# A change to a kernel

A Trainium2 kernel in raw Bass. Each change is traced through the code before it is run; then its result is given, and at the end why.

## The inputs

From the reference program:

~~~python
kernel_name = 'mk_adj_resnorm_d4_adj_r2_af9d91'
~~~

The reference program's inputs, by name, type and shape:

~~~text
x: float32 [64, 128, 128]
adj: float32 [64, 128, 128]
L0_gnn_W_rel: float32 [128, 128]
L0_gnn_b_rel: float32 [128]
L0_gnn_W_root: float32 [128, 128]
L0_gnn_ln_gamma: float32 [128]
L0_gnn_ln_beta: float32 [128]
L1_gnn_w_se: float32 [3, 128]
L1_gnn_b_se: float32 [3]
L1_gnn_conv1_w: float32 [128, 128, 1]
L1_gnn_bn1_g: float32 [128]
L1_gnn_bn1_b: float32 [128]
L1_gnn_bn1_m: float32 [128]
L1_gnn_bn1_v: float32 [128]
L1_gnn_conv2_w: float32 [128, 128, 17]
L1_gnn_bn2_g: float32 [128]
L1_gnn_bn2_b: float32 [128]
L1_gnn_bn2_m: float32 [128]
L1_gnn_bn2_v: float32 [128]
L1_gnn_w_msg: float32 [128, 128]
L1_gnn_b_msg: float32 [128]
L1_gnn_w_ih: float32 [384, 256]
L1_gnn_b_ih: float32 [384]
L1_gnn_w_hh: float32 [384, 128]
L1_gnn_b_hh: float32 [384]
L2_gnn_W0: float32 [256, 128]
L2_gnn_b0: float32 [256]
L2_gnn_W1: float32 [128, 256]
L2_gnn_b1: float32 [128]
L3_gnn_eps: float32 [1]
L3_gnn_W1: float32 [128, 256]
L3_gnn_b1: float32 [256]
L3_gnn_W2: float32 [256, 128]
L3_gnn_b2: float32 [128]
~~~

## The kernel

This version passes the check below. Parts that the changes do not touch are left out, as marked.

~~~python
from contextlib import ExitStack
import numpy as np
import concourse.bass as bass
from concourse import mybir
F32 = mybir.dt.float32
U32 = mybir.dt.uint32
ALU = mybir.AluOpType
ACT = mybir.ActivationFunctionType
X = mybir.AxisListType.X
B, N, D = 64, 128, 128
LEAF = 16
NL = N // LEAF
LQ = NL // 2
LEVELS = (32, 64, 128)
PANELS = ((0, 2), (2, 4)) + tuple((b0, 8) for b0 in range(6, N - 2, 8))
TILES = 4
SWEEPS = 40
GROUPS, STAGES = 4, 10
TURNS = ((0,), (1,), (2, 3))
FG = 16
ROOT_ITERS = 8
GB = 16
EPS = 2.0 ** -24
ROWS = ("w_keep", "w_new", "e_keep", "e_new", "pole", "weight", "z")
PLANES = (["ident", "iota", "above", "own", f"cut{LEVELS[0]}"] + [f"block{s}" for s in LEVELS]
          + [f"{n}{s}" for s in LEVELS for n in ("diag", "super")] + [f"upper{s}" for s in range(7)])
def planes():
    r, c = np.arange(N)[:, None], np.arange(N)[None, :]
    out = {"ident": r == c, "iota": c + 0 * r, "above": c > r, "own": r // 2 % 4 == c}
    for s in LEVELS:
        out[f"block{s}"] = r // s == c // s
        out[f"diag{s}"], out[f"super{s}"] = c == r % s, c == r % s - 1
        out[f"cut{s}"] = c == (r // s) * s + s // 2 - 1 + (r % s >= s // 2)
    for s in range(7):
        h = 1 << s
        out[f"upper{s}"] = (r // (2 * h) == c // (2 * h)) & (r % (2 * h) < h) & (c % (2 * h) >= h)
    return np.stack([out[n] for n in PLANES], 1).astype(np.float32)
def leaf_consts():
    i = np.arange(LEAF)
    eye = np.eye(LEAF, dtype=np.float32)
    row = np.concatenate([i, i - 100, eye.ravel(), eye[::-1].ravel()]).astype(np.float32)
    return np.broadcast_to(row, (128, row.size)).copy()
class Steps:
    def __init__(self, eng, sem):
        self.eng, self.sem, self.n = eng, sem, 0
    def __call__(self, ins):
        self.n += 1
        ins.then_inc(self.sem, 1)
        self.eng.wait_ge(self.sem, self.n)
        return ins
    def go(self, ins):
        self.n += 1
        ins.then_inc(self.sem, 1)
        return self.n
    def after(self, count):
        self.eng.wait_ge(self.sem, count)
    def rewind(self):
        self.eng.sem_clear(self.sem)
        self.n = 0
def graph_net(nc, args, outs):
    ctx = ExitStack()
    with ctx:
        def sb(name, shape, dt=F32):
            return ctx.enter_context(nc.sbuf_tensor(name, shape, dt))
        def sem(name):
            return ctx.enter_context(nc.semaphore(name))
        def scratch(name, shape):
            return nc.dram_tensor(name, shape, F32, kind="Internal").ap()
        pairs_dram = scratch("pairs_dram", (N, 2, B, N))
        turn_dram = scratch("turn_dram", (B, N, N))
        lap_dram = scratch("lap_dram", (B, N, N))
        tri_dram = scratch("tri_dram", (2, B, N))
        leaf_d_dram = scratch("leaf_d_dram", (B, N))
# ... lines 74 to 77 left out
        plane = sb("plane", [N, len(PLANES), N])
        big_a = sb("big_a", [128, N * N])
        big_b = sb("big_b", [128, N * N])
        small = sb("small", [128, 64])
        psum = ctx.enter_context(nc.psum_tensor("psum", [128, 8, 512], F32))
        pl = {n: plane[:, i, :] for i, n in enumerate(PLANES)}
        ident = pl["ident"]
        def over(ap, count, axis=1):
            ap = ap.unsqueeze(axis)
            shape = list(ap.shape)
            shape[axis] = count
            return ap.broadcast_to(shape)
        adj_g = big_b[0:B, :].rearrange("g (i j) -> g i j", i=N)
        lap_g = big_a[0:B, :].rearrange("g (i j) -> g i j", i=N)
        iota_g = pl["iota"][0:B, :]
        HALF = N // 2
        PAIRS = 2 * 8
        AW = N + PAIRS
        SLOTS = B if TILES == 1 else 128
        SPAN, OWNED, MW = 128 // TILES, B // TILES, SLOTS // TILES
        a_at = 0
        def carve(*shape):
            nonlocal a_at
            size = int(np.prod(shape))
            flat = big_a[:, a_at:a_at + size]
            a_at += size
            names = " ".join("abcd"[:len(shape)])
            return flat.rearrange(f"p ({names}) -> p {names}", **dict(zip("abcd", shape)))
        anode = carve(B, AW)
        past = carve(N, PAIRS)
        terms = carve(N, 4 + PAIRS)
        PER = 16 // TILES
        carve(AW)
        v_masked = carve(TILES, PER * (MW + 8))
        w_rows = sb("w_rows", [128, 4, N])
        scan_part = sb("dot_parts", [128, PAIRS, 4])
        VR = 8
        v_rows = big_b[:, 0:VR * N].rearrange("p (k n) -> p k n", n=N)
        tri_h = sb("tri", [128, 3, N])
        tau_h = tri_h[:, 2, :]
        gvec_h = sb("gvec", [128, 7, N])
        gs_h = sb("gs", [128, 40])
        tri_g = sb("tri_g", [B, 3, N]) if TILES > 1 else tri_h[0:B]
        tri, tau_all, gvec, gs = tri_g[:, 0:2], tri_g[:, 2], gvec_h[0:B], gs_h[0:B]
        deg = sb("deg", [B, N])
        disq = sb("disq", [B, N])
        tau_k = sb("tau_k", [N, B])
        leafc = sb("leafc", [128, 2 * LEAF + 2 * LEAF * LEAF])
        lane_at = 0
        def lane(*shape):
            nonlocal lane_at
            size = int(np.prod(shape))
            flat = big_b[:, lane_at:lane_at + size]
            lane_at += size
            names = " ".join("abcd"[:len(shape)])
            return flat.rearrange(f"p ({names}) -> p {names}", **dict(zip("abcd", shape)))
        RUNS = LQ * LEAF
        l_arr = lane(3, LQ, LEAF)
# ... lines 136 to 148 left out
        l_keep = sb("l_keep", [128, RUNS])
        vt = sb("vt", [N, B, N])
        left, right = vt[:, 0:16, :], vt[:, 16:32, :]
        cols = sb("cols", [N, 8, B])
        g_d = sb("g_d", [B, N])
# ... lines 154 to 163 left out
        consts_in = sem("consts_in")
        adj_g_in = sem("adj_g_in")
        vstep = sem("vector_step")
        vloop = sem("vector_loop_step")
        root_wanted = sem("root_wanted")
        root_ready = sem("root_ready")
        tri_ready = sem("tri_ready")
# ... lines 171 to 174 left out
        vt_cleared = sem("vt_cleared")
        leaves_in = sem("leaves_in")
        all_sem = {}
        def S(name):
            if name not in all_sem:
                all_sem[name] = sem(name)
            return all_sem[name]
        block = ctx.enter_context(nc.Block())
        A = args
        g1 = lambda i: gs[:, i:i + 1]
        update_bank = lambda c, s: s + 4 - 4 * (c % 2)
        def v_laplacian(v, st):
            v.wait_ge(adj_g_in, 16)
            v.wait_ge(consts_in, 32)
            st(v.tensor_reduce(deg[:, :], adj_g, X, ALU.add))
            v.tensor_copy(disq[:, :], deg[:, :]).then_inc(root_wanted, 1)
            v.wait_ge(root_ready, 1)
            st(v.reciprocal(disq[:, :], disq[:, :]))
            diag = big_b[0:B, ::N + 1]
            st(v.tensor_tensor(diag, diag, deg[:, :], ALU.subtract))
            st(v.tensor_tensor(adj_g, adj_g, over(disq[:, :], N, 2), ALU.mult))
            st(v.tensor_tensor(adj_g, adj_g, over(disq[:, :], N, 1), ALU.mult))
            st(v.tensor_tensor(lap_g, adj_g, adj_g.rearrange("g i j -> g j i"), ALU.add))
            st(v.tensor_scalar(adj_g, lap_g, -0.5, None, ALU.mult))
            v.sem_inc(S("lap_ready"), 1)
        def v_tridiagonal(v, st, lp):
            st(v.memset(tri_h[:, :, :], 0.0))
            st(v.memset(w_rows[:, :, :], 0.0))
            st(v.memset(gs_h[:, 0:1], 1e-30))
            v.sem_inc(S("tri_started"), 1)
            h1 = lambda i: gs_h[0:SLOTS, i:i + 1]
            s2x, s2, rt, nz, nnz, nz1, t1, t0, be, db, b1, tau, pv, a2, half_tau2, neg_tau, bs = (h1(i) for i in range(1, 18))
            vec = lambda i: gvec_h[0:SLOTS, i, :]
            col, stale, base, red, scaled, coef, junk = (vec(i) for i in range(7))
            own = pl["own"][0:SLOTS, 0:4]
            V = v_rows[0:SLOTS]
            P, T = past[0:SLOTS], terms[0:SLOTS]
            d_, e_, tau_ = (tri_h[0:SLOTS, i, :] for i in range(3))
            v.wait_ge(S("lap_stored"), 16)
            st(v.memset(v_rows[:, :, :], 0.0))
            st(v.memset(v_rows[:, 0, 1:2], 1.0))
            v.sem_inc(S("rows_zero"), 1)
            def reflect(k, j):
                x = slice(k + 2, N)
                al = col[:, k + 1:k + 2]
                n_x = lp.go(v.tensor_tensor_reduce(junk[:, x], col[:, x], col[:, x], 1.0, 0.0, ALU.mult, ALU.add, s2x))
                lp.go(v.tensor_copy(d_[:, k:k + 1], col[:, k:k + 1]))
                if j > 0:
                    lp.go(v.tensor_copy(P[:, k + 1:, 2 * j - 1], w_rows[0:SLOTS, (k - 1) % 4, k + 1:]))
                lp.after(n_x)
                v.scalar_tensor_tensor(s2, al, al, s2x, ALU.mult, ALU.add).then_inc(root_wanted, 1)
                lp.go(v.tensor_scalar(nz, s2x, 0.0, None, ALU.is_gt))
                n_t = lp.go(v.tensor_scalar(t1, al, 0.0, -1.0, ALU.is_ge, ALU.mult))
# ... lines 228 to 232 left out
                v.wait_ge(root_ready, k + 2)
                lp(v.reciprocal(t0, rt))
                lp(v.scalar_tensor_tensor(t0, s2, t0, rt, ALU.mult, ALU.add))
                lp(v.scalar_tensor_tensor(t0, t0, t1, al, ALU.mult, ALU.subtract))
                n_b = lp.go(v.scalar_tensor_tensor(b1, t0, nnz, nz1, ALU.mult, ALU.add))
                n_e = lp.go(v.scalar_tensor_tensor(be, t0, nz, al, ALU.mult, ALU.add))
                lp.go(v.tensor_tensor(db, t0, nz, ALU.mult))
                lp.after(n_b)
                n_b = lp.go(v.reciprocal(b1, b1))
                lp.after(n_e)
                n_e = lp.go(v.scalar_tensor_tensor(bs, be, 0.0, be, ALU.is_equal, ALU.add))
                lp.after(n_b)
                v.tensor_scalar(V[:, k % VR, x], col[:, x], b1, None, ALU.mult).then_inc(S("v_row"), 1)
                lp.after(n_e)
                n_e = lp.go(v.reciprocal(bs, bs))
                lp.go(v.tensor_copy(e_[:, k:k + 1], be))
                lp.after(n_e)
# ... lines 250 to 253 left out
            def advance(k, u, size):
                j, w = u, N - k - 1
                live = slice(k + 1, N)
                vk = V[:, k % VR, live]
                many = 2 * j
                if u < size - 1:
# ... lines 260 to 266 left out
                    if j:
                        lp(v.tensor_tensor(base[:, live], base[:, live], stale_col, ALU.add))
                    else:
                        lp(v.tensor_copy(base[:, live], stale_col))
                if k >= VR - 1:
# ... lines 272 to 281 left out
                if j:
                    dots = y[:, :, w:].rearrange("p r d -> p d r")
                    n_d = lp.go(v.tensor_tensor(part[:, 0:many, :], dots, over(own, many, 1), ALU.mult))
                n_y = lp.go(v.tensor_tensor(T[:, live, 0:4], y[:, :, 0:w].rearrange("p r n -> p n r"), over(own, w, 1), ALU.mult))
                if j:
# ... lines 287 to 339 left out
        def v_leaves(v, st, lp):
# ... lines 341 to 380 left out
            GAM, Y, R, P, R_INV, P_INV = range(6)
# ... lines 382 to 388 left out
            G = kept(GAM)
# ... lines 390 to 493 left out
            def sweep(group, u):
# ... lines 495 to 512 left out
                lp(v.scalar_tensor_tensor(q_, df, 0.25, df, ALU.mult, ALU.mult))
                v.scalar_tensor_tensor(under[:, 0, :], e2, 1e-30, q_, ALU.max, ALU.add).then_inc(root_wanted, 1)
                lp.go(v.scalar_tensor_tensor(adf, df, -1.0, df, ALU.mult, ALU.max))
                lp.go(v.scalar_tensor_tensor(t2, df, 0.0, bl, ALU.is_equal, ALU.mult))
# ... lines 517 to 609 left out
        WIDE = GB * N
        GS = tuple(WIDE // s for s in LEVELS)
        NSOLVE = tuple(B // g for g in GS)
        SOLVES = tuple(sum(NSOLVE[:i]) for i in range(len(LEVELS)))
        PAIR = tuple(min(2, n) for n in NSOLVE)
        NPAIR = tuple(n // h for n, h in zip(NSOLVE, PAIR))
        PAIRED = tuple(sum(NPAIR[:i]) for i in range(len(LEVELS)))
        NBATCH = B // GB
# ... lines 618 to 630 left out
        def v_level_rows(v, st, lp, lev):
# ... lines 632 to 667 left out
            def side(count):
                nonlocal at_b
                at_b += count
                return big_b[:, at_b - count:at_b]
# ... lines 672 to 714 left out
            R = {n: blocks(g_rows[:, i, :]) for i, n in enumerate(ROWS)}
# ... lines 716 to 844 left out
        NODE_COLS = (("rank", lambda: g_rank[:, :]), ("pole", lambda: g_rows[:, ROWS.index("pole"), :]),
                     ("weight", lambda: g_rows[:, ROWS.index("weight"), :]), ("on", lambda: g_onout[:, :]),
                     ("d", lambda: g_dall[:, :]))
        def v_level_merge(v, st, lp, lev):
# ... lines 849 to 868 left out
            with v.Fori(0, NPAIR[lev]) as i:
                cb = lambda n: col[n][:, bass.ds(i * width, width)]
                loaded = 16 * sum(NSOLVE[x] * (N // LEVELS[x]) for x in range(lev)) + 16 * nb
                def deflation(h):
                    v.wait_ge(S("scan_rows_in"), i * (16 * nb * halves) + (loaded + 16 * nb * h))
                    lp(v.tensor_tensor(mt, new_r, allg(diag_c), ALU.mult))
                    lp(v.tensor_tensor_scan(m_r, row_tiles[:, 0, :], m_t, 0.0, ALU.mult, ALU.add))
                    lp(v.tensor_tensor(mr, mr, ekeep_r, ALU.mult))
                    lp(v.tensor_tensor(mt, enew_r, allg(super_c), ALU.mult))
                    lp(v.tensor_tensor(keep_r, mr, mt, ALU.add))
                    v.sem_inc(S("deflate_ready"), 1)
                deflation(0)
                v.wait_ge(S("pole_rows_in"), i * (16 * nb * halves) + (loaded + 16 * nb * (halves - 1)))
                lp.go(v.tensor_copy(on, cb("on")))
# ... lines 883 to 901 left out
                def invert():
                    hb, qb = blk // 2, blk // 4
                    lo, hi = mt[:, :, 0:hb], mt[:, :, hb:]
                    two, rtwo = mr[:, :, 0:hb], mr[:, :, hb:]
                    four_, rlow = mr[:, :, hb + qb:], mr[:, :, hb:hb + qb]
                    lp(v.tensor_tensor(two, lo, hi, ALU.mult))
                    lp(v.tensor_tensor(four_, two[:, :, 0:qb], two[:, :, qb:], ALU.mult))
                    lp(v.reciprocal(four_, four_))
                    lp(v.tensor_tensor(rlow, four_, two[:, :, qb:], ALU.mult))
                    lp(v.tensor_tensor(four_, four_, two[:, :, 0:qb], ALU.mult))
                    lp(v.tensor_tensor(two, rtwo, hi, ALU.mult))
                    lp(v.tensor_tensor(rtwo, rtwo, lo, ALU.mult))
                def sums(h):
                    lp(v.tensor_tensor(mt, diff[h], perp(eta, h), ALU.subtract))
                    invert()
                    lp(v.tensor_tensor(mt, wx[h], mr, ALU.mult))
                    return lp.go(v.tensor_reduce(mine(fe, h), mt, X, ALU.add))
                def park():
                    lp(v.tensor_tensor(eta, eta, on, ALU.mult))
                    lp(v.tensor_tensor(eta, eta, offv, ALU.add))
# ... lines 922 to 942 left out
                with v.Fori(0, ROOT_ITERS) as it:
# ... lines 944 to 965 left out
                    lp(v.tensor_scalar(qx, t0, 1e-30, None, ALU.max))
                    v.tensor_copy(qq, qx).then_inc(root_wanted, 1)
                    lp(v.tensor_scalar(le, aa, 0.0, None, ALU.is_le))
                    v.wait_ge(root_ready, i * (ROOT_ITERS + 1) + it + (nroot + 1))
# ... lines 970 to 994 left out
                lp(v.tensor_scalar(qx, t0, 1e-30, None, ALU.max))
                v.tensor_copy(qq, qx).then_inc(root_wanted, 1)
                lp(v.tensor_tensor(dy, org, eta, ALU.add))
                lp(v.tensor_tensor(dy, dy, on, ALU.mult))
# ... lines 999 to 1052 left out
        FB = 4
# ... lines 1054 to 1056 left out
        WF = FG * N
# ... lines 1058 to 1083 left out
        def wcut(width):
            nonlocal at
            at += width
            return wsb[:, at - width:at]
# ... lines 1088 to 1095 left out
        PB = lambda b, n=N: psum[:, b, :].rearrange("p (g n) -> p g n", g=FB)
# ... lines 1097 to 1115 left out
        def v_front_start(v, st):
            v.wait_ge(S("tri_ps"), 1)
            st(v.tensor_copy(tau_k[:, :], psum[:, 3, 0:B]))
            st(v.tensor_scalar(tau_neg[:, :], tau_k[:, :], -1.0, None, ALU.mult))
            v.wait_ge(S("weights_in"), WEIGHT_DMAS * 16)
            v.wait_ge(S("pads_zero"), 1)
            st(v.tensor_tensor(b_g[:, 0:256], b_g[:, 0:256], b_hh, ALU.add))
            v.sem_inc(S("front_ready"), 1)
            v.sem_inc(S("x2_stored"), 64)
        def v_scale(v, lp, nth):
            v.wait_ge(S("deviation"), nth)
            lp(v.reciprocal(f_ln[:, 3, :], f_ln[:, 2, :]))
            v.tensor_tensor(f_ln[:, 4, :], f_ln[:, 1, :], f_ln[:, 3, :], ALU.mult).then_inc(S("scale_ready"), 1)
        def v_residual(v, i, b):
            v.wait_ge(S("conv_ps"), i * 4 + (b + 1))
            v.scalar_tensor_tensor(four_flat(f_x1, b), psum[:, 4 + b, :], 0.0, four_flat(f_x, b), ALU.max, ALU.add).then_inc(S("x1_ready"), 1)
        def v_attend(v, i, b):
            v.wait_ge(S("e_ready"), i * 4 + (b + 1))
            v.wait_ge(S("adj_in"), i * 64 + 64)
            v.tensor_tensor(fours(f_e, b), fours(f_e, b), fours(f_adjT, b), ALU.mult).then_inc(S("at_ready"), 1)
        def v_conv_sum(v, i, b):
            v.wait_ge(S("conv2_ps"), i * 4 + (b + 1))
            v.scalar_tensor_tensor(four_flat(f_xc, b), psum[:, 4 + b, :], bn2s, four_flat(f_x1T, b), ALU.mult, ALU.add).then_inc(S("xc_wanted"), 1)
        def v_candidates(v, lp, i, pair):
            n = 0
            for b in pair:
                v.wait_ge(S("rz_ready"), i * 4 + (b + 1))
                k = gate_bank(b)
                n = lp.go(v.tensor_tensor(fours(f_nn, b), fours(f_rz, b)[:, :, 0:N], psum[:, k:k + 4, 3 * N:4 * N], ALU.mult))
            lp.after(n)
            for b in pair:
                k = gate_bank(b)
                v.tensor_tensor(fours(f_nn, b), fours(f_nn, b), psum[:, k:k + 4, 2 * N:3 * N], ALU.add).then_inc(S("n_wanted"), 1)
        def v_keep(v, i, b):
            v.wait_ge(S("rz_ready"), i * 4 + (b + 1))
            z = fours(f_rz, b)[:, :, N:2 * N]
            v.scalar_tensor_tensor(fours(f_x1, b), z, 1.0, fours(f_x1, b), ALU.add, ALU.mult).then_inc(S("mixed"), 1)
        def v_renew(v, i, b):
            v.wait_ge(S("n_ready"), i * 4 + (b + 1))
            z = fours(f_rz, b)[:, :, N:2 * N]
            v.scalar_tensor_tensor(fours(f_nn, b), z, 1.0, fours(f_nn, b), ALU.subtract, ALU.mult).then_inc(S("mixed"), 1)
        def v_updated(v, i, b):
            v.wait_ge(S("mixed"), i * 8 + (4 if b < 2 else 8))
            v.tensor_tensor(fours(f_x1, b), fours(f_x1, b), fours(f_nn, b), ALU.subtract).then_inc(S("x2_sum"), 1)
        def v_front_slot(v, lp, i, u, slot):
            if slot == "first":
# ... lines 1162 to 1201 left out
        def a_fold(a):
            for k in range(2):
                a.wait_ge(S("ln_wanted"), k + 1)
                a.activation(par_t, par_t, ACT.Sqrt).then_inc(S("ln_ready"), 1)
        def a_stats(a, src, scrap, done):
            for g in range(FG):
                ins = a.activation(scrap[:, g, :], src(g), ACT.Copy, accum_out=f_ln[:, 0, g:g + 1])
            ins.then_inc(S("stats"), 1)
            a.wait_ge(S("stats"), done + 1)
            a.mul(f_ln[:, 1, :], f_ln[:, 0, :], -1.0 / D).then_inc(S("stats"), 1)
            a.wait_ge(S("stats"), done + 2)
            for g in range(FG):
                ins = a.activation(scrap[:, g, :], src(g), ACT.Square, bias=f_ln[:, 1, g:g + 1], accum_out=f_ln[:, 2, g:g + 1])
            ins.then_inc(S("stats"), 1)
            a.wait_ge(S("stats"), done + 3)
            a.activation(f_ln[:, 2, :], f_ln[:, 2, :], ACT.Sqrt, bias=eps_ln, scale=1.0 / D).then_inc(S("deviation"), 1)
        def a_normalise(a, dst, src, nth, ready):
            a.wait_ge(S("scale_ready"), nth)
            for b in range(4):
                for g in range(4 * b, 4 * b + 4):
                    ins = a.activation(dst[:, g, :], src(g), ACT.Identity, bias=f_ln[:, 4, g:g + 1], scale=f_ln[:, 3, g:g + 1])
                ins.then_inc(S(ready), 1)
        def a_root_table(a, n):
            a.activation(sq_scrap[:, n:n + 1], eps_ln, ACT.Sqrt)
        def a_front_wide(a, i, u):
# ... lines 1227 to 1230 left out
            elif u == 1:
                for b in each:
                    a.wait_ge(S("hT_ps"), i * 4 + (b + 1))
                    a.activation(four_flat(f_hT, b), psum[:, b, :], ACT.Identity, bias=ln_b, scale=ln_g).then_inc(S("hT_ready"), 1)
                for b in each:
                    a.wait_ge(S("hw_ps"), i * 4 + (b + 1))
# ... lines 1237 to 1240 left out
            elif u == 3:
# ... lines 1242 to 1244 left out
                for b in each:
                    a.wait_ge(S("conv1_ps"), i * 4 + (b + 1))
                    a.activation(fours(f_hp, b)[:, :, 8:8 + N], PB(4 + b), ACT.Relu, bias=bn1b, scale=bn1s).then_inc(S("hp_ready"), 1)
                a.wait_ge(S("s_ps"), i * 4 + 4)
                a.activation(f_sT.rearrange("p (b g) n -> p b (g n)", b=4), psum[0:4, 0:4, :], ACT.Identity, bias=bias_se[0:4, :]).then_inc(S("sT_ready"), 1)
                a.wait_ge(S("sT_ready"), i + 1)
                a.activation(f_sq, f_sT, ACT.Square).then_inc(S("sq_ready"), 1)
            elif u == 4:
                for b in each:
                    a.wait_ge(S("dist_ps"), i * 4 + (b + 1))
                    a.activation(four_flat(f_e, b), psum[:, b, :], ACT.Exp, scale=2.0).then_inc(S("e_ready"), 1)
                a_root_table(a, 0)
            elif u in (6, 7):
# ... lines 1258 to 1292 left out
        def transposes(t, bank, src, ready, parts=N):
            for g in range(FB):
                ins = t.transpose(psum[0:parts, bank, g * N:(g + 1) * N], src(g), ident)
            ins.then_inc(ready, 1)
        def pg(bank, g):
            return psum[:, bank, g * N:(g + 1) * N]
# ... lines 1299 to 1462 left out
        def v_tail(v, st, lp):
            for q in range(GROUPS):
                for n in range(2):
                    v_scale(v, lp, 3 * GROUPS + 2 * q + n + 1)
# ... lines 1467 to 1469 left out
            def moved(dst, b, bank, ps, ready, count):
                a.wait_ge(S(ps), count)
                a.copy(four_flat(dst, b), psum[:, bank, :]).then_inc(S(ready), 1)
            def hidden(b, count, bias0, bias1):
                a.wait_ge(S("hid_ps"), count)
                a.activation(four_flat(o_h0, b), psum[:, 4 + b, :], ACT.Relu, bias=bias0).then_inc(S("hid_ready"), 1)
                a.activation(four_flat(o_h1, b), psum[:, b, :], ACT.Relu, bias=bias1).then_inc(S("hid_ready"), 1)
# ... lines 1477 to 1503 left out
        def t_tail(t):
            each, of = range(4), range(FB)
            def layer(b, w0, w1, bias):
                t.matmul(PB(4 + b), ones[:, :], bias, start=True, stop=False)
                for g in of:
                    t.matmul(pg(4 + b, g), o_h0[:, 4 * b + g, :], w0, start=False, stop=False)
                    ins = t.matmul(pg(4 + b, g), o_h1[:, 4 * b + g, :], w1, start=False, stop=g == FB - 1)
                return ins
            for q in range(GROUPS):
# ... lines 1513 to 1538 left out
                for b in each:
                    t.wait_ge(S("o_ready"), count(b))
                    for g in of:
                        ins = t.matmul(pg(b, g), vt[:, 16 * q + 4 * b + g, :], o_o[:, 4 * b + g, :], start=True, stop=True)
                    ins.then_inc(S("zo_ps"), 1)
                for b in each:
# ... lines 1545 to 1567 left out
        WEIGHT_DMAS = 19
        def a_tridiagonal(a):
            slots_v = psum[:, 1, 0:SLOTS:2]
            slots_w = psum[:, 1, N:N + SLOTS:2]
            of_own = v_masked.rearrange("p t (q m) -> p t q m", q=PER)[:, :, :, 0:8:2]
            a.wait_ge(S("tri_started"), 1)
            a.wait_ge(S("masks_zero"), 2)
            for b0, size in PANELS:
                for u in range(size):
                    k = b0 + u
                    a.wait_ge(root_wanted, k + 2)
                    a.activation(gs_h[0:SLOTS, 3:4], gs_h[0:SLOTS, 2:3], ACT.Sqrt, bias=gs_h[0:SLOTS, 0:1]).then_inc(root_ready, 1)
                    a.wait_ge(S("v_node_ps"), k + 1)
                    a.copy(of_own, slots_v.rearrange("p (t q r) -> p t q r", q=4, r=4)).then_inc(S("v_weights"), 1)
                    a.copy(anode[:, :, N + 2 * u + 1], slots_v).then_inc(S("v_column"), 1)
                    a.wait_ge(S("w_node_ps"), k + 1)
                    a.copy(anode[:, :, N + 2 * u], slots_w).then_inc(S("w_column"), 1)
        def t_tridiagonal(t):
            whole = pl["ident"][0:SLOTS, 0:SLOTS]
            for k_panel, (b0, size) in enumerate(PANELS + ((N - 2, 2),)):
                if k_panel:
                    t.wait_ge(S("w_column"), b0)
                    t.wait_ge(S("update_read"), 16 * k_panel)
                else:
                    t.wait_ge(S("tri_started"), 1)
                    t.wait_ge(S("anode_in"), 16)
                for u in range(size):
                    bank, at = (2 + u // 4, u % 4 * N) if u else (1, 0)
                    for i in range(TILES):
                        first = i * OWNED * AW + b0 + u
                        ins = t.matmul(psum[i * SPAN:(i + 1) * SPAN, bank, at:at + N],
                                       big_a[:, first:first + SPAN * AW // 2:AW // 2], ident, start=True, stop=True)
                        if u in (0, size - 1):
                            ins.then_inc(S("columns_ps" if u else "first_ps"), 1)
                if k_panel == len(PANELS):
                    break
                for u in range(size):
                    k = b0 + u
# ... lines 1606 to 1612 left out
                    for q in range(PER):
                        for i in range(TILES):
                            g = 4 * (i * PER + q)
                            ins = t.matmul(psum[i * SPAN:i * SPAN + MW, 0, 0:4 * wide], v_masked[:, i, q * MW:(q + 1) * MW],
                                           anode[:, g:g + 4, k + 1:N + 2 * u], start=q == 0, stop=q == PER - 1)
                            if q == PER - 1:
                                ins.then_inc(S("matvec_ps"), 1)
# ... lines 1620 to 1625 left out
                for c in range(4):
# ... lines 1627 to 1631 left out
                    for q in range(4):
                        for s in range(4):
                            rows = slice(32 * s, 32 * s + 2 * size)
                            ins = t.matmul(psum[:, update_bank(c, s), q * w:q * w + w], left[rows, 4 * c + q, :],
                                           right[rows, 4 * c + q, b1:N], start=True, stop=True)
                            if q == 3:
                                ins.then_inc(S(f"update_ps{s}"), 1)
        @block.vector
        def _(v):
            st, lp = Steps(v, vstep), Steps(v, vloop)
            v_fold(v, st)
            v_laplacian(v, st)
            v_tridiagonal(v, st, lp)
            v_leaves(v, st, lp)
            v.wait_ge(leaves_in, 16 * (NL + 1))
            for b in range(NBATCH):
                bs = slice(b * GB, (b + 1) * GB)
                st(v.tensor_tensor(mask_t, vt[:, bs, :], over(pl[f"cut{LEVELS[0]}"], GB, 1), ALU.mult))
                st(v.tensor_reduce(col["zn"][:, bs], mask_t, X, ALU.add))
            v.sem_inc(S("merged"), 1)
            v.sem_inc(S("solved"), 1)
            for lev in range(len(LEVELS)):
                v_level_rows(v, st, lp, lev)
                v_level_merge(v, st, lp, lev)
            v.sem_inc(S("eig_done"), 1)
            v_tail(v, st, lp)
        @block.scalar
        def _(a):
            def root(n, ap):
                a.wait_ge(root_wanted, n)
                a.activation(ap, ap, ACT.Sqrt).then_inc(root_ready, 1)
            a_fold(a)
            root(1, disq[:, :])
            a_tridiagonal(a)
            base = N - 1
            with a.Fori(0, GROUPS) as i:
                for u in range(STAGES):
                    wanted = lambda n: i * (2 * STAGES) + (2 * u + base + n)
                    a.wait_ge(root_wanted, wanted(1))
                    a.activation(l_s[:, 42:44, :], l_s[:, 40:42, :], ACT.Sqrt).then_inc(root_ready, 1)
                    if u > 0:
                        a_front_late(a, i, u - 1)
                    a_front_wide(a, i, u)
                    a.wait_ge(root_wanted, wanted(2))
                    a.activation(l_root, l_sq, ACT.Sqrt).then_inc(root_ready, 1)
                    if u == STAGES - 1:
                        a_front_late(a, i, u)
            base += SWEEPS * 2
            wide = lambda t: t.rearrange("p g n -> p (g n)")
            pall = lambda b: psum[:, b:b + 4, :].rearrange("p b n -> p (b n)")
            vt_at = lambda g0: vt[:, bass.ds(g0, GB), :]
            for lev, blk in enumerate(LEVELS):
                subs, width = GS[lev] * PAIR[lev] // GB, GS[lev] * PAIR[lev]
                for q in TURNS[lev]:
                    a_turn(a, q)
                root(base + 1, sc_w[:, 11:13, :])
                base += 1
                with a.Fori(0, NPAIR[lev]) as i:
                    for u in range(subs):
                        a.wait_ge(S("w_ps"), i * subs + (NBATCH * lev + u + 1))
                        a.copy(m_w, pall(0)).then_inc(S("w_copied"), 1)
                        a.wait_ge(S("y_ps"), i * subs + (NBATCH * lev + u + 1))
                        a.sem_inc(S("y_seen"), 1)
                        a.activation(vt_at(i * width + u * GB), pall(4).rearrange("p (g n) -> p g n", g=GB), ACT.Copy).then_inc(S("y_copied"), 1)
                        r0 = 2 * u
                        r1 = r0 + 2 if u < subs - 1 else ROOT_ITERS + 1
                        with a.Fori(0, r1 - r0) as it:
                            root(i * (ROOT_ITERS + 1) + it + (base + 1 + r0), ms[:, 15, 0:width])
                    for u in range(subs):
                        a.wait_ge(S("sec_ps"), i * subs + (NBATCH * lev + u + 1))
                        a.copy(m_w, pall(0)).then_inc(S("secT_copied"), 1)
                        a.wait_ge(S("vn_ps"), i * subs + (NBATCH * lev + u + 1))
                        a.sem_inc(S("vn_seen"), 1)
                        a.activation(vt_at(i * width + u * GB), pall(4).rearrange("p (g n) -> p g n", g=GB), ACT.Copy).then_inc(S("vt_new"), 1)
                base += NPAIR[lev] * (ROOT_ITERS + 1)
            a_tail(a)
        @block.tensor
        def _(t):
            t.wait_ge(consts_in, 32)
            t_tridiagonal(t)
            t.wait_ge(tri_ready, 1)
            t.transpose(psum[:, 3, 0:B], tau_all[:, :], ident[0:B, 0:B]).then_inc(S("tri_ps"), 1)
            t.sem_inc(S("perm_free"), 1)
            t.sem_inc(S("sec_free"), 1)
            t_front(t)
            for lev, blk in enumerate(LEVELS):
                t.wait_ge(S("merged"), lev + 1)
                t.transpose(psum[0:B, 0, 0:N], col["dn"], ident)
                t.transpose(psum[0:B, 1, 0:N], col["zn"], ident).then_inc(S("to_graph"), 1)
                t.wait_ge(S("to_graph_read"), lev + 1)
                for q in TURNS[lev]:
                    t_turn(t, q)
                t.wait_ge(S("rows_ready"), lev + 1)
                for n, (name, src) in enumerate(NODE_COLS):
                    ins = t.transpose(psum[:, 2, n * B:(n + 1) * B], src(), ident[0:B, 0:B])
                ins.then_inc(S("to_node"), 1)
                t.wait_ge(S("to_node_read"), lev + 1)
                bank = lambda b, g: psum[:, b + g // 4, (g % 4) * N:(g % 4 + 1) * N]
                subs, width = GS[lev] * PAIR[lev] // GB, GS[lev] * PAIR[lev]
                with t.Fori(0, NPAIR[lev]) as i:
                    one = lambda g: vt[:, bass.ds(g, 1), :].rearrange("p o n -> p (o n)")
                    for u in range(subs):
                        done = NBATCH * lev + u + 1
                        t.wait_ge(S("perm_ready"), i * subs + done)
                        for g in range(GB):
                            ins = t.matmul(bank(0, g), perm[:, g, :], one(i * width + u * GB + g), start=True, stop=True)
                        ins.then_inc(S("w_ps"), 1)
                        t.wait_ge(S("w_copied"), i * subs + done)
                        for g in range(GB):
                            ins = t.matmul(bank(4, g), deflate[:, g, :], w_full[:, g, :], start=True, stop=True)
                        ins.then_inc(S("y_ps"), 1)
                        t.wait_ge(S("y_ps"), i * subs + done)
                        if u < subs - 1:
                            t.sem_inc(S("perm_free"), 1)
                        t.wait_ge(S("y_copied"), i * subs + done)
                    for u in range(subs):
                        done = NBATCH * lev + u + 1
                        t.wait_ge(S("sec_ready"), i * subs + done)
                        for g in range(GB):
                            ins = t.transpose(bank(0, g), sec[:, g, :], ident)
                        ins.then_inc(S("sec_ps"), 1)
                        t.wait_ge(S("secT_copied"), i * subs + done)
                        if u < subs - 1:
                            t.sem_inc(S("sec_free"), 1)
                        for g in range(GB):
                            ins = t.matmul(bank(4, g), w_full[:, g, :], one(i * width + u * GB + g), start=True, stop=True)
                        ins.then_inc(S("vn_ps"), 1)
                        t.wait_ge(S("vt_new"), i * subs + done)
                    t.sem_inc(S("perm_free"), 1)
                    t.sem_inc(S("sec_free"), 1)
            t_tail(t)
        @block.gpsimd
        def _(p):
            p.memset(big_a[B:, 0:B * AW + AW], 0.0).then_inc(S("masks_zero"), 1)
            p.wait_ge(S("masks_zero"), 1)
            p.wait_ge(S("lap_ready"), 1)
            p.memset(v_masked[:, :, :], 0.0).then_inc(S("masks_zero"), 1)
            p.wait_ge(tri_ready, 1)
            p.memset(f_hp, 0.0).then_inc(S("pads_zero"), 1)
            p.memset(vt[:, :, :], 0.0).then_inc(vt_cleared, 1)
            pool_lp = Steps(p, S("pool_loop_step"))
            p_rotate(p, pool_lp)
            p.sem_inc(S("deflate_spread"), 1)
            for lev in range(len(LEVELS)):
                for q in TURNS[lev]:
                    p_turn(p, pool_lp, q)
                p_level(p, pool_lp, lev)
        @block.sync
        def _(sy):
            sy.dma_start(par[:, 0:15], A["columns"]).then_inc(S("par_in"), 16)
            sy.dma_start(l3_eps, A["L3_gnn_eps"].rearrange("(a b) -> a b", a=1).broadcast_to([D, 1])).then_inc(S("par_in"), 16)
            sy.dma_start(big_b[0:B, :], A["adj"].rearrange("g i j -> g (i j)")).then_inc(adj_g_in, 16)
            sy.dma_start(plane[:, :, :], A["planes"]).then_inc(consts_in, 16)
            sy.dma_start(leafc[:, :], A["leaf_consts"]).then_inc(consts_in, 16)
            row = lambda n: A[n].rearrange("(a b) -> a b", a=1)
            repeated = lambda n: row(n).unsqueeze(1).broadcast_to([1, FB, D])
            by_graph = lambda ap: ap.rearrange("p (g n) -> p g n", g=FB)
            weights = [(w_rel, A["L0_gnn_W_rel"]), (w_root, A["L0_gnn_W_root"]), (w_conv1, A["conv1T"]),
                       (w_se, A["w_seT"]), (w_msg, A["w_msgT"]),
                       (w_ih.rearrange("p (h n) -> p h n", h=2), A["w_ihT"].rearrange("(h p) n -> p h n", h=2)),
                       (w_hh, A["w_hhT"]), (w0T, A["W0T"]),
                       (w1T.rearrange("p (h n) -> p h n", h=2), A["W1T"].rearrange("(h p) n -> p h n", h=2)),
                       (w3a, A["L3_gnn_W1"]),
                       (w3b.rearrange("p (h n) -> p h n", h=2), A["L3_gnn_W2"].rearrange("(h p) n -> p h n", h=2)),
                       (conv2, A["conv2T"]), (by_graph(b_rel), repeated("L0_gnn_b_rel")), (by_graph(b_msg), repeated("L1_gnn_b_msg")),
                       (b_g[:, 0:384], row("L1_gnn_b_ih")), (b_hh, row("L1_gnn_b_hh")[:, 0:256]),
                       (b_g[:, 384:512], row("L1_gnn_b_hh")[:, 256:384]),
                       (tail_b[:, 0:D], row("L2_gnn_b1")), (tail_b[:, D:], row("L3_gnn_b2"))]
            assert len(weights) == WEIGHT_DMAS
            xd, ad = A["x"].rearrange("g n c -> n g c"), A["adjT"].rearrange("g n c -> n g c")
            x2d = x2_dram.rearrange("g n c -> n g c")
            sy.wait_ge(S("lap_ready"), 1)
            sy.dma_start(lap_dram, adj_g).then_inc(S("lap_stored"), 16)
            sy.wait_ge(S("lap_stored"), 16)
            sy.wait_ge(S("masks_zero"), 1)
            sy.dma_start(anode[:, :, 0:N], lap_dram.rearrange("g i j -> i g j")).then_inc(S("anode_in"), 16)
            sy.wait_ge(S("rows_zero"), 1)
            sy.dma_start(pairs_dram[N - 2:, 0].rearrange("k g n -> g k n"), v_rows[0::2, VR - 2:, :]).then_inc(S("ends_stored"), 16)
            for k_panel, (b0, size) in enumerate(PANELS):
                for u in range(size):
                    k = b0 + u
                    by_s = pairs_dram[k].rearrange("c (q s) n -> c s q n", s=4)
                    if u == 0 and k_panel:
                        for s in range(4):
                            sy.wait_ge(S(f"update_ps{s}"), 4 * k_panel)
                    for c, row, stored in ((0, v_rows[0::2, k % VR, :], "v"), (1, w_rows[0::2, k % 4, :], "w")):
                        sy.wait_ge(S(f"{stored}_row"), k + 1)
                        sy.dma_start(pairs_dram[k, c], row).then_inc(S(f"{stored}_stored"), 16)
# ... lines 1820 to 1859 left out
            for b in range(NL):
                rr = slice(b * LEAF, (b + 1) * LEAF)
                sy.dma_start(vt[rr, :, rr], leaf_v_dram[:, b].rearrange("g c r -> c g r")).then_inc(leaves_in, 16)
            sy.dma_start(col["dn"], leaf_d_dram.rearrange("g n -> n g"), allow_slow_non_contiguous=True).then_inc(leaves_in, 16)
            vd = pairs_dram[:, 0]
            turned = turn_dram.rearrange("g n c -> n g c")
            for lev in range(len(LEVELS)):
# ... lines 1867 to 1869 left out
                for q in TURNS[lev]:
                    at = slice(FG * q, FG * q + FG)
                    if q:
                        sy.wait_ge(S("turn_ps"), 4 * q)
# ... lines 1874 to 1885 left out
                    def rows_from(tiles, kinds, h, came):
                        first = (i * PAIR[lev] + h) * GS[lev]
                        for b in range(nb):
                            rr = slice(b * blk, (b + 1) * blk)
                            src = of_block[b][kinds, first:first + GS[lev], :]
                            sy.dma_start(tiles[rr].rearrange("p r (g n) -> p r g n", n=blk),
                                         src.unsqueeze(0).broadcast_to([blk, src.shape[0], GS[lev], blk])).then_inc(S(came), 16)
# ... lines 1893 to 1903 left out
            def tail_loads(q):
                at = slice(FG * q, FG * q + FG)
                for dst, src in zip(o_in[q % 2], (turned, x2d, ad)):
                    sy.dma_start(dst, src[:, at, :]).then_inc(S("tail_in"), 16)
# ... lines 1908 to 1937 left out
def kernel(**inputs):
    from concourse import bacc as _bacc
    from concourse.bass_utils import run_bass_kernel_spmd as _run
    nc = _bacc.Bacc("TRN2", target_bir_lowering=False, num_devices=1)
    arrays = layouts(inputs)
    args = {n: nc.dram_tensor(n, a.shape, mybir.dt.from_np(a.dtype), kind="ExternalInput").ap() for n, a in arrays.items()}
    out = nc.dram_tensor("out", (B, N, D), F32, kind="ExternalOutput").ap()
    graph_net(nc, args, {"out": out})
    return _run(nc, [arrays], core_ids=[0]).results[0]["out"]
~~~

## The check

Each version is built for the chip and then run in the instruction-level simulator with its race detector on. The run must end, and the outputs must be finite and agree with the reference within bounds. A version can fail by a data race, a semaphore race, a deadlock, NaN or inf, wrong values, a read of memory that it has not written, or a refusal by the build. The simulator fills memory that was never written with NaN and refuses most reads of bytes that still belong to an earlier tile.

## Change 1, to the kernel above

~~~diff
--- before.py
+++ after.py
@@ -87,10 +87,9 @@
             shape = list(ap.shape)
             shape[axis] = count
             return ap.broadcast_to(shape)
-        adj_g = big_b[0:B, :].rearrange("g (i j) -> g i j", i=N)
-        lap_g = big_a[0:B, :].rearrange("g (i j) -> g i j", i=N)
         iota_g = pl["iota"][0:B, :]
         HALF = N // 2
+        adj_h, adjT_h = (big_b[:, k * HALF * N:(k + 1) * HALF * N].rearrange("p (i j) -> p i j", j=N) for k in range(2))
         PAIRS = 2 * 8
         AW = N + PAIRS
         SLOTS = B if TILES == 1 else 128
@@ -119,8 +118,6 @@
         gs_h = sb("gs", [128, 40])
         tri_g = sb("tri_g", [B, 3, N]) if TILES > 1 else tri_h[0:B]
         tri, tau_all, gvec, gs = tri_g[:, 0:2], tri_g[:, 2], gvec_h[0:B], gs_h[0:B]
-        deg = sb("deg", [B, N])
-        disq = sb("disq", [B, N])
         tau_k = sb("tau_k", [N, B])
         leafc = sb("leafc", [128, 2 * LEAF + 2 * LEAF * LEAF])
         lane_at = 0
@@ -184,19 +181,38 @@
         g1 = lambda i: gs[:, i:i + 1]
         update_bank = lambda c, s: s + 4 - 4 * (c % 2)
         def v_laplacian(v, st):
-            v.wait_ge(adj_g_in, 16)
+            part = [slice(h * B, (h + 1) * B) for h in range(2)]
+            own_dis, own_deg, dis = gvec_h[:, 0, 0:HALF], gvec_h[:, 1, 0:HALF], gvec_h[:, 2, :]
+            own_neg, dis_neg = gvec_h[:, 3, 0:HALF], gvec_h[:, 4, :]
+            v.wait_ge(adj_g_in, 32)
+            st(v.tensor_reduce(own_deg, adj_h, X, ALU.add))
+            v.tensor_copy(own_dis, own_deg).then_inc(root_wanted, 1)
             v.wait_ge(consts_in, 32)
-            st(v.tensor_reduce(deg[:, :], adj_g, X, ALU.add))
-            v.tensor_copy(disq[:, :], deg[:, :]).then_inc(root_wanted, 1)
             v.wait_ge(root_ready, 1)
-            st(v.reciprocal(disq[:, :], disq[:, :]))
-            diag = big_b[0:B, ::N + 1]
-            st(v.tensor_tensor(diag, diag, deg[:, :], ALU.subtract))
-            st(v.tensor_tensor(adj_g, adj_g, over(disq[:, :], N, 2), ALU.mult))
-            st(v.tensor_tensor(adj_g, adj_g, over(disq[:, :], N, 1), ALU.mult))
-            st(v.tensor_tensor(lap_g, adj_g, adj_g.rearrange("g i j -> g j i"), ALU.add))
-            st(v.tensor_scalar(adj_g, lap_g, -0.5, None, ALU.mult))
-            v.sem_inc(S("lap_ready"), 1)
+            st(v.reciprocal(own_dis, own_dis))
+            for h in range(2):
+                for to in part:
+                    n_dis = st.go(v.tensor_copy(dis[to, h * HALF:(h + 1) * HALF], own_dis[part[h]]))
+            st.after(n_dis)
+            for h in range(2):
+                diag = big_b[part[h], h * HALF:HALF * N:N + 1]
+                n_diag = st.go(v.tensor_tensor(diag, diag, own_deg[part[h]], ALU.subtract))
+            st.after(n_diag)
+            st(v.tensor_tensor(adj_h, adj_h, over(own_dis, N, 2), ALU.mult))
+            st.go(v.tensor_scalar(own_neg, own_dis, -0.5, None, ALU.mult))
+            st(v.tensor_scalar(dis_neg, dis, -0.5, None, ALU.mult))
+            st(v.tensor_tensor(adj_h, adj_h, over(dis_neg, HALF, 1), ALU.mult))
+            v.wait_ge(adj_g_in, 64)
+            for h in range(2):
+                diag = big_b[part[h], HALF * N + h * HALF:2 * HALF * N:N + 1]
+                n_diag = st.go(v.tensor_tensor(diag, diag, own_deg[part[h]], ALU.subtract))
+            st.after(n_diag)
+            st(v.tensor_tensor(adjT_h, adjT_h, over(dis, HALF, 1), ALU.mult))
+            st(v.tensor_tensor(adjT_h, adjT_h, over(own_neg, N, 2), ALU.mult))
+            for c in range(2):
+                rows = slice(c * HALF // 2, (c + 1) * HALF // 2)
+                st(v.tensor_tensor(adj_h[:, rows], adj_h[:, rows], adjT_h[:, rows], ALU.add))
+                v.sem_inc(S("lap_ready"), 1)
         def v_tridiagonal(v, st, lp):
             st(v.memset(tri_h[:, :, :], 0.0))
             st(v.memset(w_rows[:, :, :], 0.0))
@@ -210,7 +226,8 @@
             V = v_rows[0:SLOTS]
             P, T = past[0:SLOTS], terms[0:SLOTS]
             d_, e_, tau_ = (tri_h[0:SLOTS, i, :] for i in range(3))
-            v.wait_ge(S("lap_stored"), 16)
+            v.wait_ge(S("lap_stored"), 32)
+            v.wait_ge(S("lap_stored2"), 32)
             st(v.memset(v_rows[:, :, :], 0.0))
             st(v.memset(v_rows[:, 0, 1:2], 1.0))
             v.sem_inc(S("rows_zero"), 1)
@@ -1590,7 +1607,7 @@
                     t.wait_ge(S("update_read"), 16 * k_panel)
                 else:
                     t.wait_ge(S("tri_started"), 1)
-                    t.wait_ge(S("anode_in"), 16)
+                    t.wait_ge(S("anode_in"), 64)
                 for u in range(size):
                     bank, at = (2 + u // 4, u % 4 * N) if u else (1, 0)
                     for i in range(TILES):
@@ -1661,7 +1678,7 @@
                 a.wait_ge(root_wanted, n)
                 a.activation(ap, ap, ACT.Sqrt).then_inc(root_ready, 1)
             a_fold(a)
-            root(1, disq[:, :])
+            root(1, gvec_h[:, 0, 0:HALF])
             a_tridiagonal(a)
             base = N - 1
             with a.Fori(0, GROUPS) as i:
@@ -1762,7 +1779,7 @@
             t_tail(t)
         @block.gpsimd
         def _(p):
-            p.memset(big_a[B:, 0:B * AW + AW], 0.0).then_inc(S("masks_zero"), 1)
+            p.memset(big_a[:, 0:B * AW + AW], 0.0).then_inc(S("masks_zero"), 1)
             p.wait_ge(S("masks_zero"), 1)
             p.wait_ge(S("lap_ready"), 1)
             p.memset(v_masked[:, :, :], 0.0).then_inc(S("masks_zero"), 1)
@@ -1780,9 +1797,12 @@
         def _(sy):
             sy.dma_start(par[:, 0:15], A["columns"]).then_inc(S("par_in"), 16)
             sy.dma_start(l3_eps, A["L3_gnn_eps"].rearrange("(a b) -> a b", a=1).broadcast_to([D, 1])).then_inc(S("par_in"), 16)
-            sy.dma_start(big_b[0:B, :], A["adj"].rearrange("g i j -> g (i j)")).then_inc(adj_g_in, 16)
+            for h in range(2):
+                sy.dma_start(adj_h[h * B:(h + 1) * B], A["adj"][:, h * HALF:(h + 1) * HALF, :]).then_inc(adj_g_in, 16)
             sy.dma_start(plane[:, :, :], A["planes"]).then_inc(consts_in, 16)
             sy.dma_start(leafc[:, :], A["leaf_consts"]).then_inc(consts_in, 16)
+            for h in range(2):
+                sy.dma_start(adjT_h[h * B:(h + 1) * B], A["adjT"][:, h * HALF:(h + 1) * HALF, :]).then_inc(adj_g_in, 16)
             row = lambda n: A[n].rearrange("(a b) -> a b", a=1)
             repeated = lambda n: row(n).unsqueeze(1).broadcast_to([1, FB, D])
             by_graph = lambda ap: ap.rearrange("p (g n) -> p g n", g=FB)
@@ -1800,11 +1820,18 @@
             assert len(weights) == WEIGHT_DMAS
             xd, ad = A["x"].rearrange("g n c -> n g c"), A["adjT"].rearrange("g n c -> n g c")
             x2d = x2_dram.rearrange("g n c -> n g c")
-            sy.wait_ge(S("lap_ready"), 1)
-            sy.dma_start(lap_dram, adj_g).then_inc(S("lap_stored"), 16)
-            sy.wait_ge(S("lap_stored"), 16)
+            lap_stored = ("lap_stored", "lap_stored2")
+            strips = [[slice(h * HALF + c * HALF // 2, h * HALF + (c + 1) * HALF // 2) for h in range(2)] for c in range(2)]
             sy.wait_ge(S("masks_zero"), 1)
-            sy.dma_start(anode[:, :, 0:N], lap_dram.rearrange("g i j -> i g j")).then_inc(S("anode_in"), 16)
+            for c in range(2):
+                sy.wait_ge(S("lap_ready"), c + 1)
+                for h, rows in enumerate(strips[c]):
+                    sy.dma_start(lap_dram[:, rows, :], adj_h[h * B:(h + 1) * B, c * HALF // 2:(c + 1) * HALF // 2])\
+                        .then_inc(S(lap_stored[c]), 16)
+            for c in range(2):
+                sy.wait_ge(S(lap_stored[c]), 32)
+                for rows in strips[c]:
+                    sy.dma_start(anode[rows, :, 0:N], lap_dram[:, rows, :].rearrange("g i j -> i g j")).then_inc(S("anode_in"), 16)
             sy.wait_ge(S("rows_zero"), 1)
             sy.dma_start(pairs_dram[N - 2:, 0].rearrange("k g n -> g k n"), v_rows[0::2, VR - 2:, :]).then_inc(S("ends_stored"), 16)
             for k_panel, (b0, size) in enumerate(PANELS):
~~~

### Trace

1. The diff, hunk by hunk.
 - `adj_g`, `lap_g` go; `adj_h` and `adjT_h` are the two 8192-element halves of each `big_b` row, [128, 64, 128].
 - `deg`, `disq` go (128 floats each), so space shrinks.
 - `v_laplacian` uses partition p = h*64+g, rows h*64..h*64+63 of graph g; `gvec_h` planes 0-4 are scratch; `lap_ready` reaches 2.
 - `v_tridiagonal` waits for `lap_stored` 32 and `lap_stored2` 32.
 - `t_tridiagonal` waits for `anode_in` 64.
 - ScalarE takes the root in `gvec_h[:, 0, 0:HALF]`.
 - GpSimd clears all partitions of `big_a[:, 0:B*AW+AW]`.
 - Sync: four adjacency loads, then stores and loads in strips.

2. Loads. `A["adj"][:, h*64:(h+1)*64, :]` is [64,64,128] into `adj_h[h*64:(h+1)*64]`, the same shape. `A["adjT"]` exists already: `ad = A["adjT"].rearrange("g n c -> n g c")`, so its dims are g, n, c and 64 x 128 x 128. Whether adjT holds adj transposed per graph lies in `layouts`, which is left out; the name and `f_adjT` agree with that. The `adj_g_in` increments are 16 each: two for adj, two for adjT. Does `v.wait_ge(adj_g_in, 32)` pin the adj loads? All four DMAs may be in flight on one semaphore. The sync queue issues adj h0, adj h1, plane, leafc, adjT h0, adjT h1 with no wait between. The total can climb to 32 from part of adj h0/h1 plus part of adjT. The Trainium skill's DMA page says exactly this: with two DMAs in flight on one semaphore, an engine's completions of a later DMA can fill the count, so the earlier one need not have landed; it also says completion is not FIFO per issuing engine.

3. Is anything else between them? Before the change the semaphore had one DMA and the wait 16, closed. `consts_in` 32 is a full total of its two DMAs, closed. `par_in` is separate. In the new order, VectorE at `v.wait_ge(adj_g_in, 32)` holds nothing back on the sync side: the sync engine reaches the adjT `dma_start` lines without any wait. So 32 is an intermediate value of a semaphore whose unordered increments sum to 64. The question is whether anything guarantees that the first 32 are adj's. For equal k = 16, each SDMA engine posts one +1 per DMA, and that write is strongly ordered after earlier writes of that engine. Engine e's third +1 (adjT h0) may come before engine f's second (adj h1). So, as far as the printed lines show, 32 can be met by different increments. No printed line closes this.

4. The same pattern elsewhere in the passing code: `lap_stored` had one DMA; `S("v_stored")` and `weights_in` use totals where the printed waits are visible (`WEIGHT_DMAS * 16`, which is 19*16). `leaves_in` waits `16*(NL+1)`, the total. `par_in` readers lie in `v_fold`, left out. `scan_rows_in` waits `16*nb*h` increments on top of `loaded`, an intermediate value, but whether the issuing of the next ones is ordered after the consumer is in omitted lines. So the passing code offers no settled instance of an unguarded intermediate wait. The author's own use of `lap_stored` and `lap_stored2` as two names for two strips shows a distinction between groups in flight that `adj_g_in` does not make.

5. `lap_stored` check: strip c=0 has two stores, +32 on `lap_stored`; c=1 two on `lap_stored2`. Each wait is the full total. `anode_in` gets 4*16 = 64, the total. Strips c=0 are rows 0-31 and 64-95; c=1 are 32-63 and 96-127. Source `adj_h[h*64:.., c*32:(c+1)*32]` holds rows h*64+c*32.., matching. Destination `anode[rows, :, 0:N]` takes 32 partitions; agreed.

6. `lap_ready`: VectorE adds 1 after each strip; sync waits 1 and 2 and GpSimd 1; one incrementing engine, monotonic. Each `st` waited for the write before `sem_inc`. Closed. For strip 1 VectorE writes `adj_h[:, 32:64]`, disjoint from the store of strip 0.

7. `big_a` clear: formerly `lap_g` used partitions 0-63 of `big_a`. Now no Laplacian lands there, so clearing all partitions early conflicts with whom? The anode loads wait for `masks_zero` 1. `v_masked` begins at 64*144 + 128*16 + 128*20 + 144 = 13968; the clear ends at 9360, partly in `past` (9216-11263), disjoint from `v_masked`. Second memset raises it to 2 after `masks_zero` 1 was waited for. Whether `v_fold` or earlier code writes `big_a` is unseen.

8. Vector arithmetic. `own_deg` and `own_dis` are [128,64]; `st(reduce)` then the copy with `root_wanted`, so ScalarE `root(1, ...)` starts after `own_dis` is written; `root_ready` 1 precedes the reciprocal. The `dis` copies cross partitions from 0-63 to 64-127, a single input each, equal [64,64] shapes, legal start partitions 0 and 64. Two-input operands: `diag` with `own_deg[part[h]]`, both at the same start. h=0 diagonal `big_b[0:64, 0:8192:129]` counts ceil(8192/129) = 64 elements; h=1 `64:8192:129` gives ceil(8128/129) = 64 (63*129 = 8127, +64 = 8191). For adjT, start 8192 and 8256, again 64 each. `st.after(n_diag)` waits on the last; `st.go` numbers accumulate on the semaphore, and the VectorE queue is strict FIFO by the PSUM page, so the count covers both.

9. `own_neg` by `st.go`, then `st(dis_neg)` waits for n beyond it; closed. Values: adj_h becomes -0.5*(A-D) scaled by dis_i dis_j, and adjT_h likewise; the sum is the symmetric 0.5(L+L^T), with L the scaled D-A, equal to before up to rounding.

10. `gvec_h` partitions' later readers: `v_tridiagonal` uses gvec as scratch on the same engine after `st`; unwritten columns of `gvec_h[:, 0, 64:]` are not read by these lines. ScalarE's root is already met. `v_rows` memset over `big_b` elements 0-1023 waits for both stores, totals 32.

11. Weighing. On arithmetic and strips the change holds. What remains is `v.wait_ge(adj_g_in, 32)` with four unordered DMAs on one semaphore, followed by `wait_ge(adj_g_in, 64)`: as far as the printed lines show, 32 can be met by different increments. A checker that tracks semaphores would see this on every schedule, since the issues have no wait between them. On the printed lines the data access that follows (`tensor_reduce` of `adj_h`) would also be unordered, but the ambiguity sits at the wait itself. The forecast is a semaphore race there, ahead of any wrong value.

Verdict before the run: it fails with a semaphore race (chance of passing: 12 in 100).

### Result

The version passed the check. It also gave the right result on a Trainium2 chip.

## Why change 1 passed

A near version failed with a semaphore race:

~~~text
SemaphoreRace: SP (I-31781) waits for semaphore $118 lap_stored >= 32, which can be met by SP (I-31775) (incremented it to 16), SP (I-31776) (incremented it to 32) and also by SP (I-31778) (incremented it to 48), SP (I-31779) (incremented it to 64): on hardware the wait may pass after either.
~~~

From that version to this one (the hunks that bear on the fault; 2 others are left out):

~~~diff
--- before.py
+++ after.py
@@ -219,5 +227,6 @@
             P, T = past[0:SLOTS], terms[0:SLOTS]
             d_, e_, tau_ = (tri_h[0:SLOTS, i, :] for i in range(3))
-            v.wait_ge(S("lap_stored"), 64)
+            v.wait_ge(S("lap_stored"), 32)
+            v.wait_ge(S("lap_stored2"), 32)
             st(v.memset(v_rows[:, :, :], 0.0))
             st(v.memset(v_rows[:, 0, 1:2], 1.0))
@@ -1812,4 +1821,5 @@
             xd, ad = A["x"].rearrange("g n c -> n g c"), A["adjT"].rearrange("g n c -> n g c")
             x2d = x2_dram.rearrange("g n c -> n g c")
+            lap_stored = ("lap_stored", "lap_stored2")
             strips = [[slice(h * HALF + c * HALF // 2, h * HALF + (c + 1) * HALF // 2) for h in range(2)] for c in range(2)]
             sy.wait_ge(S("masks_zero"), 1)
@@ -1818,7 +1828,7 @@
                 for h, rows in enumerate(strips[c]):
                     sy.dma_start(lap_dram[:, rows, :], adj_h[h * B:(h + 1) * B, c * HALF // 2:(c + 1) * HALF // 2])\
-                        .then_inc(S("lap_stored"), 16)
+                        .then_inc(S(lap_stored[c]), 16)
             for c in range(2):
-                sy.wait_ge(S("lap_stored"), 64 if c else 32)
+                sy.wait_ge(S(lap_stored[c]), 32)
                 for rows in strips[c]:
                     sy.dma_start(anode[rows, :, 0:N], lap_dram[:, rows, :].rearrange("g i j -> i g j")).then_inc(S("anode_in"), 16)
~~~

The easiest place to break is the two-strip round trip through `lap_dram`. Sync issues both strips' stores before either wait on their completion, so all four may be in flight. The near version put all four on `lap_stored`, and its first SP wait asked for 32 of a final 64. The message says that 32 could be met by I-31775 and I-31776, or by I-31778 and I-31779, which by their counts of 16, 32, 48 and 64 are the first and second strips' stores. The `anode` load could then read rows of `lap_dram` not yet landed.

`.then_inc(S(lap_stored[c]), 16)` gives each strip its own semaphore. `sy.wait_ge(S(lap_stored[c]), 32)` is then the full total of two stores, and VectorE waits for both totals before clearing `v_rows` over `big_b`. The deciding rule comes from the message. The Trainium skill's DMA page agrees: completions of a later DMA can fill the count.

`v.wait_ge(adj_g_in, 32)` has a similar shape, with four loads totalling 64 and no printed line ordering the adjT loads after it. It stands in this version, which passed, so the checker did not reject it; whether the near version had it is not printed. Why the checker accepts it is not printed either. The simulator pass settles nothing about the chip; the chip run gave the right result, which shows no ordering guarantee.

The trace in hindsight. Step 11 went wrong. Step 3 correctly found that no printed line holds the adjT loads behind `v.wait_ge(adj_g_in, 32)`, and the DMA page supports that concern. Step 11 then asserted that "A checker that tracks semaphores would see this on every schedule", which the code does not state. The lack of a printed wait between the issues was treated as a certain report. The printed code did show a difference worth weighing: the `plane` and `leafc` loads lie between the two pairs. That should have lowered certainty, though by itself it does not prove safety or explain the checker.

Step 5 correctly closed the two strip totals. Step 4 was right that the two names make a distinction that `adj_g_in` does not make, but it counted `v_stored` among semaphores with visible waits, but no wait on it is printed. Step 7 left `past` open: sync's `masks_zero` wait precedes the stores for which VectorE waits before its panel work.

To carry over. When a DMA round trip is split into groups in flight together, check that each group's wait is the full total of its own semaphore. Treat a partial total on a shared semaphore as a hazard under the DMA page when an increment that the wait does not count is ordered neither after the wait nor after the increments that it counts, and the waiter does not already know that the counted DMAs have completed, but do not call a checker report certain merely because issue is unordered.
